# A change to a kernel

A Trainium2 kernel in raw Bass. Each change is traced through the code before it is run; then its result is given, and at the end why.

## The inputs

From the reference program:

~~~python
kernel_name = 'mk_early_fusion_d2_tok_img256_r4_3bea68'
~~~

The reference program's inputs, by name, type and shape:

~~~text
x: float32 [8, 3, 128, 128]
txt: float32 [8, 128, 64]
L0_tok_Wp: float32 [768, 64]
L0_tok_bp: float32 [64]
L0_tok_W1: float32 [2, 64]
L0_tok_b1: float32 [64]
L0_tok_W2: float32 [64, 64]
L0_tok_b2: float32 [64]
L0_attn_W_alpha: float32 [64, 64]
L0_attn_W_beta: float32 [64, 64]
L0_attn_W_unary: float32 [64, 64]
L0_attn_b_unary: float32 [64]
L0_attn_W_r: float32 [64, 64]
L0_ffn_ln1_w: float32 [64]
L0_ffn_ln2_w: float32 [64]
L0_ffn_wq: float32 [64, 64]
L0_ffn_wk: float32 [32, 64]
L0_ffn_wv: float32 [32, 64]
L0_ffn_wo: float32 [64, 64]
L0_ffn_router_w: float32 [8, 64]
L0_ffn_w1: float32 [8, 170, 64]
L0_ffn_w2: float32 [8, 64, 170]
L0_ffn_w3: float32 [8, 170, 64]
L1_attn_Wt: float32 [64, 32]
L1_attn_Wx: float32 [32, 64]
L1_attn_bh: float32 [32]
L1_attn_Wa: float32 [32, 1]
L1_attn_ba: float32 [1]
L1_ffn_Wr: float32 [64, 8]
L1_ffn_br: float32 [8]
L1_ffn_W1: float32 [8, 64, 128]
L1_ffn_b1: float32 [8, 128]
L1_ffn_W2: float32 [8, 128, 64]
L1_ffn_b2: float32 [8, 64]
L1_ffn_gamma: float32 [64]
L1_ffn_beta: float32 [64]
~~~

## The kernel

This version passes the check below. Parts that the changes do not touch are left out, as marked.

~~~python
from contextlib import ExitStack
import numpy as np
import concourse.bass as bass
from concourse import mybir
ALU = mybir.AluOpType
ACT = mybir.ActivationFunctionType
F32 = mybir.dt.float32
BF16 = mybir.dt.bfloat16
X = mybir.AxisListType.X
B = 8
CH, HW, PS = 3, 128, 16
NPS = HW // PS
NPATCH = NPS * NPS
TXT = 128
N = NPATCH + TXT
D = 64
P = N // 2
NT = 2 * B
TOK = B * N
KC = CH * PS * PS // 128
PAIRS = B // 2
CW = 2 * N
NH, NKV, HD = 4, 2, 16
NE, HID = 8, 170
HALL = NE * HID
MT = -(-HALL // 128)
MPAD = MT * 128
U = 32
IB = 128 // U
NCH = P // IB
RND = 8
FE = 128
CAP = float(-(-TOK * 5 // (4 * 8)))
NEG = -1e30
QK = (5, 0)
FILLS = 13
RSQ = {}
_at = 0
for _name, _n in (("z1", PAIRS), ("z2", PAIRS), ("xn", 1), ("xr", 1), ("z3", PAIRS), ("z4", PAIRS), ("y", PAIRS)):
    RSQ[_name] = _at
    _at += _n
W64 = {}
_at = 0
for _name, _n in (("Wa", D), ("Wb", D), ("Wu", D + 1), ("WrT", D), ("ln1", 1), ("ln2", 1),
                  ("q", 128), ("k", 128), ("ks", 128), ("v", NKV * HD),
# ... lines 46 to 52 left out
for _name, _n in (("ident", 128), ("qtab", N), ("cos", N), ("sin", N), ("head", NH), ("rank", NE), ("wo", D),
                  ("w2", MT * D), ("was", RND * U), ("ba", 1), ("bh", 1), ("gamma", D), ("beta", D),
                  ("e2", NE * D)):
# ... lines 56 to 58 left out
def early_fusion(nc, patches, wpatch, txt, w64_d, e1row, tok66, tok3, c128_d, b2_d, idb_d, sel_d, rep_d, mask_d, hot_d, out):
    qrows = nc.dram_tensor("qrows", (2, B, 3, P, U), BF16, kind="Internal").ap()
    with ExitStack() as ctx:
        def sb(name, shape, dt=F32):
            return ctx.enter_context(nc.sbuf_tensor(name, shape, dt))
        S = {n: ctx.enter_context(nc.semaphore(n)) for n in (
            "ld_x", "ld_txt", "ld_w64", "ld_row", "ld_c", "ld_tok", "ld_b", "ld_b2", "ld_hot", "st_q", "ld_q0", "ld_q", "st_out",
            "filled", "gc_ready", "gt_ready", "lnw_ready", "rep_ready",
            "dve", "ctr", "var", "veps", "rstd", "fo",
            "hid_mm", "hid", "emb_mm", "emb", "embT", "h0",
            "gmm",
            "z1", "zT_mm", "zT", "gv_mm", "v_sb", "zv_mm", "zv", "p_mm", "p_sb", "lo_mm", "hz1", "h1",
            "xn", "z2", "xT_mm", "xT", "v_mm", "vall", "qk_mm", "rope_cs", "keys", "headq", "vb", "s_mm", "nmax", "p_exp", "pnorm",
            "pt_mm", "pt_sb", "y_mm", "y_sb", "pr_mm", "x2",
            "xr", "rT_mm", "rT", "lg_mm", "lg_max", "lg_exp", "wp3", "wT_mm", "wT", "up_mm", "silu", "bw", "hh",
            "dn_mm", "ym", "ymT_mm", "h2",
            "z3", "aT_mm", "aT", "q_mm", "k_mm", "qp", "kb", "kp", "bld_mm", "tanh", "al_mm", "al_sb", "amax", "aexp", "pn",
            "pt2_mm", "pt2", "c_mm", "h3",
            "z4", "fT_mm", "fT", "msum", "rl_mm", "rl_max", "rl_exp", "ld_mm", "r2max", "r2exp", "e2exp",
            "wd", "zb", "wdT_mm", "wdT", "b2w_mm", "dg", "wB_mm", "bB_mm", "wbc", "w2s", "e1_mm", "gelu", "e2_mm", "oT",
            "o_mm", "y_out")}
        w64 = sb("w64", [128, NW64])
        c128 = sb("c128", [128, NC128])
        xP = sb("xP", [128, KC, B * NPATCH])
        wpT = sb("wpT", [128, KC, D])
        t66 = sb("t66", [D + 2, D])
# ... lines 85 to 90 left out
        GT = sb("GT", [D, D])
        GC = sb("GC", [128, 2 * D])
        def w(name, lo=0, hi=None):
            at, n = W64[name]
            return w64[:, at + lo:at + (n if hi is None else hi)]
        def c(name):
            at, n = C128[name]
            return c128[:, at:at + n]
        ident = c("ident")
        H = sb("H", [P, NT, D])
        Z = sb("Z", [P, NT, D])
        Y = sb("Y", [P, NT, D])
        XN = sb("XN", [P, NT, D])
        HZ = sb("HZ", [P, NT, D])
        V = XN
        stat = sb("stat", [P, NT, 6])
        mv = sb("mv", [P, NT, 2])
        rstd = sb("rstd", [P, NT])
        mhalf = sb("mhalf", [P, NT])
        r2 = sb("r2", [P, NT])
        dg = sb("dg", [P, NT])
        TA = sb("TA", [128, TOK])
        TB = sb("TB", [128, TOK])
        embS = sb("embS", [D, B * NPATCH])
        ZV = sb("ZV", [D, B * D])
        PB = sb("PB", [128, B, D])
        Vall = sb("Vall", [P, NT, NKV, 2 * HD])
        Vb = sb("Vb", [P, 4, NKV, 2 * HD])
        headq = sb("headq", [128, NH, CW])
        SP_ = sb("SP_", [128, 2, 2, NH, 3 * P])
# ... lines 121 to 124 left out
        PT = SP_[0:P, 1]
        yT = sb("yT", [128, CW])
        ones = sb("ones", [128, 128])
# ... lines 128 to 136 left out
        QA = up_sb[:, :, :, :].rearrange("p a b n -> p (a b n)")[:, 0:TOK]
# ... lines 138 to 142 left out
        RH = sb("RH", [3 * U + 6, B, 2, N], BF16)
        LQ_ = sb("LQ_", [128, B, NCH, 128], BF16)
        LQ = LQ_[0:3 * U + 6]
        TH = SP_[:, :, :, :, :].rearrange("p a b c d -> p (a b c d)")[:, 0:12 * CW].rearrange("p (s j n) -> p s j n", s=4, j=3)
        AL = headq[:, 0, :].rearrange("p (a n) -> p a n", a=2)
# ... lines 148 to 150 left out
        rt = sb("rt", [B, 16, NE])
        rs = sb("rs", [B, 24])
        wdT = sb("wdT", [NE, B])
        b2w = sb("b2w", [B, D])
        dgw = Vall[0:B].rearrange("p t k e -> p (t k e)")[:, 0:B * (NE + D)]
        wBC = sb("wBC", [128, B, NE])
        bBC = HZ[:, 8:16, :]
        W2S = SP_[:, :, :, :, :].rearrange("p a b c d -> p (a b c d)")[:, 0:B * NE * D].rearrange(
            "p (b e d) -> p b e d", b=B, e=NE)
        G1 = LQ_[:, :, :, :].rearrange("p b c q -> p (b c q)").bitcast(F32).rearrange(
            "p (g e n) -> p g e n", g=PAIRS, e=NE)
        oT = headq[:, 2, :].rearrange("p (s n) -> p s n", s=2)
        ps = ctx.enter_context(nc.psum_tensor("ps", [128, 8, 512], F32))
        def bank(i, rows, *dims):
            n = 1
            for x in dims:
                n *= x
            v = ps[0:rows, i, 0:n]
            if len(dims) == 2:
                v = v.rearrange("p (a b) -> p a b", a=dims[0])
            if len(dims) == 3:
                v = v.rearrange("p (a b c) -> p a b c", a=dims[0], b=dims[1])
            return v
        def mm(out_, lhsT, rhs, start=True, stop=True, **k):
            return nc.tensor.matmul(out_, lhsT, rhs, start=start, stop=stop, **k)
        def bc(ap, n):
            return ap.unsqueeze(2).to_broadcast([ap.shape[0], ap.shape[1], n])
        def after(eng, name, n):
            if not isinstance(n, int) or n > 0:
                eng.wait_ge(S[name], n)
        block = ctx.enter_context(nc.Block())
        @block.sync
        def _(sp):
            for k in range(KC):
                sp.dma_start(xP[:, k, :], patches[:, k, :]).then_inc(S["ld_x"], 16)
            sp.dma_start(c128[:, :], c128_d).then_inc(S["ld_c"], 16)
            sp.wait_ge(S["qp"], 1)
            for half in range(2):
                sp.dma_start(qrows[half].rearrange("b a p u -> p (b a) u"),
                             qp[:, half, :, :, :].rearrange("p b a u -> p (b a) u")).then_inc(S["st_q"], 16)
            sp.wait_ge(S["st_q"], 32)
            for b in range(B):
                for half in range(2):
                    row = 3 * U + 3 * half
                    sp.dma_start(LQ[row:row + 3, b, :, :].rearrange("o c q -> o (c q)"),
                                 qrows[half, b].rearrange("a p u -> a (p u)")).then_inc(S["ld_q" if b else "ld_q0"], 16)
            for g in range(PAIRS):
                sp.wait_ge(S["y_out"], g + 1)
                for i in range(2):
                    sp.dma_start(out[2 * g:2 * g + 2, i * P:(i + 1) * P, :].rearrange("b p d -> p b d"),
                                 Y[:, 4 * g + i:4 * g + 4:2, :]).then_inc(S["st_out"], 16)
            sp.wait_ge(S["st_out"], 32 * PAIRS)
        @block.gpsimd
        def _(pool):
            pool.dma_start(idb[:, :], idb_d).then_inc(S["ld_b"], 16)
            pool.dma_start(rep[:, :], rep_d).then_inc(S["ld_b"], 16)
            pool.dma_start(sel[:, :], sel_d).then_inc(S["ld_b"], 16)
            pool.dma_start(mask[:, :], mask_d).then_inc(S["ld_b"], 16)
            pool.dma_start(RH[3 * U:3 * U + 6, :, :, :], hot_d).then_inc(S["ld_hot"], 16)
            fills = [(w64[D:128, :], 0.0), (GC[D:128, :], 0.0), (PB[D:128, :, :], 0.0), (TB[D:128, :], 0.0),
                     (ms[D:128, :], 0.0), (TA[D:128, :], 0.0),
                     (TA[D:D + 1, :], 1.0), (TB[D:D + 1, :], 1.0), (ms[D:D + 1, :], 1.0), (hid[D:D + 2, :], 1.0),
                     (ones[:, :], 1.0), (mhalf[:, :], -0.5), (Vall[:, :, :, :], 0.0)]
            for n, (ap, value) in enumerate(fills):
                if n:
                    pool.wait_ge(S["filled"], n)
                nc.gpsimd.memset(ap, value).then_inc(S["filled"], 1)
            pool.wait_ge(S["filled"], FILLS)
            pool.dma_start(w64[D:D + 1, W64["e1"][0]:NW64], e1row).then_inc(S["ld_row"], 16)
            def rsqrt(n, out_, in_, eps):
                pool.wait_ge(S["var"], n)
                nc.gpsimd.tensor_scalar(out_, in_, eps, None, ALU.add).then_inc(S["veps"], 1)
                pool.wait_ge(S["veps"], n)
                half = mhalf[:, 0:out_.shape[1]]
                nc.gpsimd.tensor_tensor(out_, out_, half, ALU.pow).then_inc(S["rstd"], 1)
            def layer_rstd(name, c):
                rsqrt(RSQ[name] + c + 1, rstd[:, 4 * c:4 * c + 4], mv[:, 4 * c:4 * c + 4, 1], 1e-5)
            for g in range(PAIRS):
                layer_rstd("z1", g)
            pool.wait_ge(S["z1"], PAIRS)
            nc.gpsimd.tensor_tensor(HZ[:, :, :], H[:, :, :], Z[:, :, :], ALU.add).then_inc(S["hz1"], 1)
            for g in range(PAIRS):
                layer_rstd("z2", g)
            rsqrt(RSQ["xn"] + 1, r2[:, :], r2[:, :], 1e-6)
            for g in range(PAIRS):
                pool.wait_ge(S["rope_cs"], g + 1)
                nc.gpsimd.tensor_tensor(TB[:, g * CW:(g + 1) * CW], kcs[:, 0, :], kcs[:, 1, :], ALU.add
                                        ).then_inc(S["keys"], 1)
            def head_queries(g):
                after(pool, "s_mm", g * 2)
                nc.gpsimd.tensor_tensor(headq[:, :, :], QA[:, bass.ds(g * CW, CW)].unsqueeze(1).to_broadcast([128, NH, CW]),
                                        bc(c("head"), CW), ALU.mult).then_inc(S["headq"], 1)
            pool.wait_ge(S["keys"], PAIRS)
            head_queries(0)
            with pool.Fori(1, PAIRS) as g:
                head_queries(g)
            rsqrt(RSQ["xr"] + 1, r2[:, :], r2[:, :], 1e-6)
            for name in ("z3", "z4", "y"):
                for g in range(PAIRS):
                    layer_rstd(name, g)
        @block.scalar
        def _(act):
            act.dma_start(wpT[:, :, :], wpatch).then_inc(S["ld_tok"], 16)
            act.dma_start(t66[:, :], tok66).then_inc(S["ld_tok"], 16)
            act.dma_start(t3[:, :], tok3).then_inc(S["ld_tok"], 16)
            act.dma_start(w64[0:D, :], w64_d).then_inc(S["ld_w64"], 16)
            act.dma_start(H[NPATCH:P, 0:NT:2, :], txt[:, 0:P - NPATCH, :].rearrange("b p d -> p b d")
# ... lines 258 to 270 left out
            def feature_major(dst, done, ready):
                for g in range(PAIRS):
                    act.wait_ge(done, g + 1)
                    nc.scalar.copy(dst[0:D, g * CW:(g + 1) * CW], bank(g, D, CW)).then_inc(ready, 1)
# ... lines 275 to 313 left out
            def silus(g):
                for m in range(MT):
                    rows = min(128, HALL - 128 * m)
                    act.wait_ge(S["up_mm"], g * MT + (m + 1))
                    after(act, "bw", g * MT + max(m - 1, 0))
                    nc.scalar.activation(silu[0:rows, m % 2, :], ps[0:rows, 3 * (m % 2), 0:CW],
                                         ACT.Silu).then_inc(S["silu"], 1)
                    if m == 1 and not isinstance(g, int):
                        out_ready(g - 1)
            def out_ready(g):
                act.wait_ge(S["dn_mm"], g * MT + MT)
                nc.scalar.copy(ym[:, :], bank(6, 128, N)).then_inc(S["ym"], 1)
# ... lines 326 to 334 left out
            def softmax_exp(b):
                act.wait_ge(S["amax"], b + 1)
                nc.scalar.activation(AL[:, 0, :], AL[:, 0, :], ACT.Exp, bias=ast[:, 0, 1:2], accum_out=ast[:, 0, 2:3])
                nc.scalar.activation(AL[0:64, 1, :], AL[0:64, 1, :], ACT.Exp, bias=ast[0:64, 1, 1:2],
                                     accum_out=ast[0:64, 1, 2:3]).then_inc(S["aexp"], 1)
            def tanhs(b):
                for r in range(RND):
                    act.wait_ge(S["bld_mm"], b * RND + (r + 1))
                    after(act, "al_mm", b * RND + (r - 3))
                    nc.scalar.activation(TH[:, r % 4, :, :], ps[:, 3 * (r % 2):3 * (r % 2) + 3, 0:CW],
                                         ACT.Tanh).then_inc(S["tanh"], 1)
                    if r == 3 and b > 0:
                        softmax_exp(b - 1)
            tanhs(0)
            for b in range(1, B):
                tanhs(b)
            softmax_exp(B - 1)
            feature_major(TA, S["fT_mm"], S["fT"])
            def gelus(g):
                for e in range(NE):
                    act.wait_ge(S["e1_mm"], g * NE + (e + 1))
                    nc.scalar.activation(G1[:, g, e, :], ps[:, e % 4, 0:CW], ACT.Gelu).then_inc(S["gelu"], 1)
            act.wait_ge(S["rl_max"], 1)
            nc.scalar.activation(rt[:, 1, :], rt[:, 0, :], ACT.Exp, accum_out=rs[:, 1:2]).then_inc(S["rl_exp"], 1)
            gelus(0)
            act.wait_ge(S["r2max"], 1)
            nc.scalar.activation(rt[:, 4, :], rt[:, 3, :], ACT.Exp, accum_out=rs[:, 3:4]).then_inc(S["r2exp"], 1)
            gelus(1)
            act.wait_ge(S["e2exp"], 1)
            nc.scalar.activation(rs[:, 11:12], rs[:, 10:11], ACT.Exp).then_inc(S["e2exp"], 1)
            gelus(2)
            act.wait_ge(S["wdT_mm"], 1)
            nc.scalar.copy(wdT[:, :], bank(5, NE, B)).then_inc(S["wdT"], 1)
            act.wait_ge(S["b2w_mm"], 1)
            nc.scalar.copy(b2w[:, :], bank(6, B, D)).then_inc(S["wdT"], 1)
            gelus(3)
            act.wait_ge(S["bB_mm"], 1)
            nc.scalar.copy(bBC[:, :, :], bank(7, P, B, D)).then_inc(S["wbc"], 1)
            for g in range(PAIRS):
                act.wait_ge(S["e2_mm"], g + 1)
                after(act, "o_mm", g - 1)
                nc.scalar.copy(oT[:, g % 2, :], bank(4 + g % 2, 128, N)).then_inc(S["oT"], 1)
        @block.vector
        def _(dve):
            count = [0]
            def link(ins, base=0):
                count[0] += 1
                ins.then_inc(S["dve"], 1)
                dve.wait_ge(S["dve"], base + count[0])
            V_ = nc.vector
            def stats(src, name, g):
                for t in range(4 * g, 4 * g + 4):
                    last = V_.bn_stats(stat[:, t, :], src[:, t, :])
                link(last)
                for t in range(4 * g, 4 * g + 4):
                    last = V_.bn_aggr(mv[:, t, :], stat[:, t, :])
                last.then_inc(S["var"], 1)
            def centre(src, dst, name, g):
                dve.wait_ge(S["var"], RSQ[name] + g + 1)
                t = slice(4 * g, 4 * g + 4)
                V_.tensor_tensor(dst[:, t, :], src[:, t, :], bc(mv[:, t, 0], D), ALU.subtract).then_inc(S["ctr"], 1)
            def scaled(dst, name, g):
                dve.wait_ge(S["rstd"], RSQ[name] + g + 1)
                dve.wait_ge(S["ctr"], CTR[name] + g + 1)
                t = slice(4 * g, 4 * g + 4)
                return V_.tensor_tensor(dst[:, t, :], dst[:, t, :], bc(rstd[:, t], D), ALU.mult)
            CTR = {name: k * PAIRS for k, name in enumerate(("z1", "z2", "z3", "z4", "y"))}
            def norm(src, dst, name, done, chunks=range(PAIRS)):
                ready = []
                for g in chunks:
                    stats(src, name, g)
                    centre(src, dst, name, g)
                    if ready:
                        scaled(dst, name, ready[-1]).then_inc(S[done], 1)
                    ready.append(g)
                scaled(dst, name, ready[-1]).then_inc(S[done], 1)
# ... lines 411 to 420 left out
            dve.wait_ge(S["h0"], 1)
            dve.wait_ge(S["ld_txt"], 32)
            norm(H, Z, "z1", "z1")
            dve.wait_ge(S["z1"], PAIRS)
            for q in range(PAIRS):
                dve.wait_ge(S["v_sb"], q + 1)
# ... lines 427 to 434 left out
                                        ALU.subtract)
            link(last)
            dve.wait_ge(S["hz1"], 1)
            V_.scalar_tensor_tensor(H[:, :, :], Y[:, :, :], 1.0 / N, HZ[:, :, :], ALU.mult, ALU.add).then_inc(S["h1"], 1)
            dve.wait_ge(S["h1"], 1)
            norm(H, Z, "z2", "z2")
            dve.wait_ge(S["z2"], PAIRS)
            link(V_.tensor_tensor(r2[:, :], rstd[:, :], rstd[:, :], ALU.mult))
            V_.tensor_tensor(r2[:, :], r2[:, :], mv[:, :, 1], ALU.mult).then_inc(S["var"], 1)
            dve.wait_ge(S["rstd"], RSQ["xn"] + 1)
            V_.tensor_tensor(XN[:, :, :], Z[:, :, :], bc(r2[:, :], D), ALU.mult).then_inc(S["xn"], 1)
            for g in range(PAIRS):
                dve.wait_ge(S["qk_mm"], g + 1)
                after(dve, "keys", g)
                for j, (dst, tab) in enumerate(((QA[:, g * CW:(g + 1) * CW], "qtab"), (kcs[:, 0, :], "cos"),
                                                (kcs[:, 1, :], "sin"))):
                    last = V_.tensor_tensor(dst.rearrange("p (i n) -> p i n", i=2),
                                            ps[:, QK[g % 2] + j, 0:CW].rearrange("p (i n) -> p i n", i=2),
                                            c(tab).unsqueeze(1).to_broadcast([128, 2, N]), ALU.mult)
                last.then_inc(S["rope_cs"], 1)
            def maxima(g, i, base=0):
                dve.wait_ge(S["s_mm"], g * 2 + (i + 1))
                V_.tensor_reduce(nmx[:, i, 0, :], ps[0:P, 4 * i:4 * i + 4, 0:P], axis=X, op=ALU.max)
                link(V_.tensor_reduce(nmx[:, i, 1, :], ps[0:P, 4 * i:4 * i + 4, P:3 * P], axis=X, op=ALU.max), base)
                V_.tensor_scalar(nmx[:, i, :, :], nmx[:, i, :, :], -(HD ** -0.5), None, ALU.mult).then_inc(S["nmax"], 1)
            def divide(g, i, base=0):
                dve.wait_ge(S["p_exp"], g * 2 + (i + 1))
                link(V_.reciprocal(asum[:, i, :, :], asum[:, i, :, :]), base)
                V_.tensor_tensor(Pex[:, i, :, 0:P], Pex[:, i, :, 0:P], bc(asum[:, i, 0, :], P), ALU.mult)
                V_.tensor_tensor(Pex[:, i, :, P:3 * P], Pex[:, i, :, P:3 * P], bc(asum[:, i, 1, :], N),
                                 ALU.mult).then_inc(S["pnorm"], 1)
            def residual(g, i):
                dve.wait_ge(S["pr_mm"], g * 2 + (i + 1))
                V_.tensor_tensor(Y[:, bass.ds(g * 4 + 2 * i, 2), :], bank(4 * i + 2, P, 2, D),
                                 Z[:, bass.ds(g * 4 + 2 * i, 2), :], ALU.add).then_inc(S["x2"], 1)
# ... lines 470 to 472 left out
            CHB = 4
            def attend(g):
                count[0] = b0
                base = g * CHB
                divide(g, 0, base)
                divide(g, 1, base)
                for i in range(2):
                    residual(g, i)
                    maxima(g + 1, i, base)
                assert count[0] - b0 == CHB
# ... lines 483 to 493 left out
            V_.tensor_scalar(r2[:, :], r2[:, :], 1.0 / D, None, ALU.mult).then_inc(S["var"], 1)
            dve.wait_ge(S["rstd"], RSQ["xr"] + 1)
            V_.tensor_tensor(XN[:, :, :], Y[:, :, :], bc(r2[:, :], D), ALU.mult).then_inc(S["xr"], 1)
# ... lines 497 to 505 left out
            def first_max(src, dst, s):
                link(V_.tensor_reduce(s, src, axis=X, op=ALU.max))
                link(V_.tensor_tensor(dst, src, bc(s, NE), ALU.is_equal))
                link(V_.tensor_tensor(dst, dst, rank, ALU.mult))
                link(V_.tensor_reduce(s, dst, axis=X, op=ALU.max))
                link(V_.tensor_tensor(dst, dst, bc(s, NE), ALU.is_equal))
# ... lines 512 to 520 left out
            def split3(src, hi, mid, lo, rest):
                link(V_.tensor_copy(hi, src))
                link(V_.tensor_tensor(rest, src, hi, ALU.subtract))
                link(V_.tensor_copy(mid, rest))
                return V_.tensor_tensor(lo, rest, mid, ALU.subtract)
            split3(pr[:, :, :], wp3[:, :, 0, :], wp3[:, :, 1, :], wp3[:, :, 2, :], lg[:, :, :]).then_inc(S["wp3"], 1)
            def add_mixture(g):
                dve.wait_ge(S["ymT_mm"], g + 1)
                V_.tensor_tensor(H[:, bass.ds(g * 4, 4), :].rearrange("p (i h) d -> p i h d", i=2),
                                 H[:, bass.ds(g * 4, 4), :].rearrange("p (i h) d -> p i h d", i=2),
                                 bank(7, P, 2, 2, D).rearrange("p h i d -> p i h d"), ALU.add).then_inc(S["h2"], 1)
# ... lines 532 to 563 left out
                def seen(ap):
                    return ap[:, cols].rearrange("p (b n) -> p b n", b=2)
# ... lines 566 to 620 left out
            V_.tensor_scalar(rt[:, 2, :], rt[:, 1, :], rs[:, 1:2], None, ALU.mult).then_inc(S["wd"], 1)
# ... lines 622 to 631 left out
            def first_max8(src, dst, s):
                link(V_.tensor_reduce(s, src, axis=X, op=ALU.max))
                link(V_.tensor_scalar(dst, src, s, None, ALU.is_equal))
                link(V_.tensor_tensor(dst, dst, c("rank")[0:B], ALU.mult))
                link(V_.tensor_reduce(rs[:, 4:5], dst, axis=X, op=ALU.max))
                link(V_.tensor_scalar(dst, dst, rs[:, 4:5], None, ALU.is_equal))
# ... lines 638 to 643 left out
            link(V_.scalar_tensor_tensor(rt[:, 11, :], rt[:, 10, :], rs[:, 11:12], rt[:, 8, :], ALU.mult, ALU.add))
            link(V_.reciprocal(rs[:, 12:13], rs[:, 12:13]))
            V_.tensor_scalar(rt[:, 12, :], rt[:, 11, :], rs[:, 12:13], None, ALU.mult).then_inc(S["wd"], 1)
            dve.wait_ge(S["wd"], 2)
            eye = ident[0:B, 0:B]
            V_.tensor_tensor(dgw[:, 0:B * NE].rearrange("p (b e) -> p b e", b=B),
                             rt[:, 12, :].unsqueeze(1).to_broadcast([B, B, NE]), bc(eye, NE), ALU.mult)
            dve.wait_ge(S["wdT"], 2)
            V_.tensor_tensor(dgw[:, B * NE:].rearrange("p (b e) -> p b e", b=B),
                             b2w[:, :].unsqueeze(1).to_broadcast([B, B, D]), bc(eye, D), ALU.mult).then_inc(S["dg"], 1)
            dve.wait_ge(S["wB_mm"], 1)
            V_.tensor_copy(wBC[:, :, :], bank(6, 128, B, NE)).then_inc(S["wbc"], 1)
            dve.wait_ge(S["wbc"], 2)
            for i in range(B):
                V_.tensor_tensor(W2S[:, i, :, :], c("e2").rearrange("p (e d) -> p e d", e=NE),
                                 bc(wBC[:, i, :], D), ALU.mult).then_inc(S["w2s"], 1)
                if i == 1:
                    V_.tensor_tensor(Z[:, :, :].rearrange("p (b h) d -> p b h d", h=2),
                                     Z[:, :, :].rearrange("p (b h) d -> p b h d", h=2),
                                     bBC.unsqueeze(2).to_broadcast([P, B, 2, D]), ALU.add)
                    V_.tensor_tensor(H[:, :, :], H[:, :, :], c("beta")[0:P].unsqueeze(1).to_broadcast([P, NT, D]),
                                     ALU.add).then_inc(S["zb"], 1)
            dve.wait_ge(S["zb"], 1)
            def last_norm(g):
                t = slice(4 * g, 4 * g + 4)
                link(scaled(Y, "y", g))
                link(V_.tensor_tensor(Y[:, t, :], Y[:, t, :], c("gamma")[0:P].unsqueeze(1).to_broadcast([P, 4, D]),
                                      ALU.mult))
                V_.tensor_tensor(Y[:, t, :], Y[:, t, :], H[:, t, :], ALU.add).then_inc(S["y_out"], 1)
            for g in range(PAIRS):
                dve.wait_ge(S["o_mm"], g + 1)
                V_.tensor_tensor(Y[:, 4 * g:4 * g + 4, :].rearrange("p (i h) d -> p i h d", i=2),
                                 Z[:, 4 * g:4 * g + 4, :].rearrange("p (i h) d -> p i h d", i=2),
                                 bank(6 + g % 2, P, 2, 2, D).rearrange("p h i d -> p i h d"), ALU.add).then_inc(S["fo"], 1)
                dve.wait_ge(S["fo"], g + 1)
                stats(Y, "y", g)
                centre(Y, Y, "y", g)
                if g:
                    last_norm(g - 1)
            last_norm(PAIRS - 1)
        @block.tensor
        def _(pe):
            pe.wait_ge(S["ld_tok"], 48)
            mm(bank(0, D, NPATCH), t3[:, 0:D], t3[:, D:]).then_inc(S["hid_mm"], 1)
            pe.wait_ge(S["ld_w64"], 16)
            mm(bank(1, D, D), w("Wa")[0:D], w("Wb")[0:D])
            mm(bank(2, D + 1, D), w("Wu")[0:D], w("WrT")[0:D])
            mm(bank(3, D, D), w("Wb")[0:D], w("Wa")[0:D]).then_inc(S["gmm"], 1)
            for k in range(KC):
                pe.wait_ge(S["ld_x"], 16 * KC) if k == 0 else None
                mm(bank(4, D, B * NPATCH), wpT[:, k, :], xP[:, k, :], start=(k == 0), stop=False)
            pe.wait_ge(S["hid"], 1)
            pe.wait_ge(S["filled"], FILLS)
            mm(bank(4, D, B, NPATCH), t66[:, :], hid[:, :].unsqueeze(1).to_broadcast([D + 2, B, NPATCH]),
               start=False, stop=True).then_inc(S["emb_mm"], 1)
            pe.wait_ge(S["emb"], 1)
            pe.wait_ge(S["ld_c"], 16)
            for b in range(B):
                last = nc.tensor.transpose(bank(5, NPATCH, B, D)[:, b, :], embS[:, b * NPATCH:(b + 1) * NPATCH],
                                           ident[0:D, 0:D])
            last.then_inc(S["embT"], 1)
            def transposes(src, ready, done, each=True):
                for g in range(PAIRS):
                    pe.wait_ge(ready, g + 1 if each else 1)
                    for t in range(4):
                        last = nc.tensor.transpose(bank(g, D, 4, P)[:, t, :], src[:, 4 * g + t, :], ident[0:P, 0:P])
                    last.then_inc(done, 1)
# ... lines 711 to 728 left out
            for q in range(2):
                for t in range(8):
                    a = (8 * q + t) * P
                    last = mm(bank(2 + q, P, 8, D)[:, t, :], TA[:, a:a + P], PB[:, (8 * q + t) // 2, :])
                last.then_inc(S["lo_mm"], 1)
            pe.wait_ge(S["lnw_ready"], 1)
            transposes(XN, S["xn"], S["xT_mm"], each=False)
            pe.wait_ge(S["xT"], PAIRS)
            pe.wait_ge(S["ld_b"], 64)
            for g in range(PAIRS):
                for t in range(4 * g, 4 * g + 4):
                    last = mm(bank(4, P, NT, NKV * HD)[:, t, :], TB[:, t * P:(t + 1) * P], w("v"))
                if g == PAIRS - 1:
                    last.then_inc(S["v_mm"], 1)
                after(pe, "rope_cs", g - 1)
                for j, name in enumerate(("q", "k", "ks")):
                    last = mm(ps[:, QK[g % 2] + j, 0:CW], w(name), TB[:, g * CW:(g + 1) * CW])
                last.then_inc(S["qk_mm"], 1)
            def scores(g, i):
                if i == 0:
                    pe.wait_ge(S["headq"], g + 1)
                after(pe, "x2", g * 2 + (i - 1))
                for h in range(NH):
                    for t in range(2):
                        a = i * N + t * P
                        mm(ps[0:P, 4 * i + h, t * P:t * P + (t + 1) * P], headq[:, h, a:a + P],
                           TB[:, bass.ds(g * CW + i * N, (t + 1) * P)], stop=False, skip_group_check=True)
                        last = mm(ps[0:P, 4 * i + h, 2 * t * P:(2 * t + 1) * P], idb[0:P, 0:P], mask[:, :],
                                  start=False, skip_group_check=True)
                last.then_inc(S["s_mm"], 1)
            def probs_to_keys(g, i):
                pe.wait_ge(S["pnorm"], g * 2 + (i + 1))
                for h in range(NH):
                    for at in (0, P, 2 * P):
                        last = nc.tensor.transpose(ps[0:P, 4 * i + h, at:at + P], Pex[:, i, h, at:at + P],
                                                   ident[0:P, 0:P])
                last.then_inc(S["pt_mm"], 1)
# ... lines 766 to 784 left out
            def attend(g):
                probs_to_keys(g, 0)
                weigh(g, 0)
                probs_to_keys(g, 1)
                scores(g + 1, 0)
                weigh(g, 1)
                scores(g + 1, 1)
# ... lines 792 to 809 left out
            def up(g, m):
                rows = min(128, HALL - 128 * m)
                bk = 3 * (m % 2)
                before = g * MT + max(m - 1, 0)
                rhs = TA[:, bass.ds(g * CW, CW)]
                after(pe, "silu", before)
                mm(ps[0:rows, bk, 0:CW], w("w1", 128 * m, 128 * m + rows), rhs)
                after(pe, "bw", before)
                mm(ps[0:rows, bk + 1, 0:CW], w("w3", 128 * m, 128 * m + rows), rhs)
            def spread_weights(g, m):
                rows = min(128, HALL - 128 * m)
                mm(ps[0:rows, 3 * (m % 2) + 2, 0:CW], sel[:, 128 * m:128 * m + rows],
                   wT[:, bass.ds(g * CW, CW)]).then_inc(S["up_mm"], 1)
            def down(g, m):
                rows = min(128, HALL - 128 * m)
                pe.wait_ge(S["hh"], g * MT + (m + 1))
                if m == 0:
                    after(pe, "ym", g)
                w2 = c("w2").rearrange("p (m d) -> p m d", m=MT)[0:rows, m, :]
                for i in range(2):
                    last = mm(ps[64 * i:64 * i + 64, 6, 0:N], w2, hh[0:rows, m % 2, i * N:(i + 1) * N],
                              start=(m == 0), stop=(m == MT - 1), skip_group_check=True)
                last.then_inc(S["dn_mm"], 1)
            def to_tokens(g):
                pe.wait_ge(S["ym"], g + 1)
                for t in range(2):
                    last = nc.tensor.transpose(bank(7, P, 2, 2 * D)[:, t, :], ym[:, t * P:(t + 1) * P], ident)
                last.then_inc(S["ymT_mm"], 1)
# ... lines 838 to 869 left out
            def build(b, r):
                after(pe, "tanh", b * RND + (r - 1))
                for j in range(3):
                    last = mm(ps[:, 3 * (r % 2) + j, 0:CW],
                              LQ[:, bass.ds(b, 1), RND * j + r, :].rearrange("p o q -> p (o q)"),
                              RH[:, bass.ds(b, 1), :, :].rearrange("p o s n -> p (o s n)"))
                last.then_inc(S["bld_mm"], 1)
            def contract(b, r):
                pe.wait_ge(S["tanh"], b * RND + (r + 1))
                if r == 0:
                    after(pe, "al_sb", b)
                for j in range(3):
                    for s in range(2):
                        n = j + 3 * s
                        last = mm(ps[32 * (n % 4):32 * (n % 4) + 32, 6, N * (n // 4):N * (n // 4) + N], was[:, r, :],
                                  TH[:, r % 4, j, s * N:(s + 1) * N], start=(r == 0 and n < 4), stop=(r == RND - 1),
                                  skip_group_check=True)
                last.then_inc(S["al_mm"], 1)
            def keys_first(b):
                pe.wait_ge(S["pn"], b + 1)
                for t in range(2):
                    nc.tensor.transpose(bank(7, P, 2, N)[:, t, 0:128], AL[:, 0, t * P:(t + 1) * P], ident)
                    last = nc.tensor.transpose(bank(7, P, 2, N)[:, t, 128:N], AL[0:64, 1, t * P:(t + 1) * P],
                                               ident[0:64, 0:64])
                last.then_inc(S["pt2_mm"], 1)
            def values(b):
                pe.wait_ge(S["pt2"], b + 1)
                for q in range(2):
                    for t in range(2):
                        last = mm(bank(7, P, 2, D)[:, q, :], PT2[:, t, q * P:(q + 1) * P],
                                  Z[:, bass.ds(b * 2 + t, 1), :].rearrange("p o d -> p (o d)"),
                                  start=(t == 0), stop=(t == 1))
                last.then_inc(S["c_mm"], 1)
            def image(b):
# ... lines 904 to 908 left out
                if b == 1:
                    pe.wait_ge(S["ld_q"], 32 * (B - 1))
                for r in range(RND):
                    build(b, r)
# ... lines 913 to 922 left out
                image(b)
            contract(B - 1, RND - 2)
            contract(B - 1, RND - 1)
            keys_first(B - 1)
            values(B - 1)
            transposes(Z, S["z4"], S["fT_mm"])
            def hidden(g):
                for e in range(NE):
                    after(pe, "gelu", g * NE + (e - 3))
                    mm(ps[:, e % 4, 0:CW], w("e1", e * FE, (e + 1) * FE), TA[:, g * CW:(g + 1) * CW]
                       ).then_inc(S["e1_mm"], 1)
            pe.wait_ge(S["ld_row"], 16)
            pe.wait_ge(S["msum"], 1)
            mm(bank(4, B, NE), ms[:, :], w("wr")).then_inc(S["rl_mm"], 1)
            hidden(0)
            pe.wait_ge(S["wd"], 1)
            mm(bank(5, B, NE), ones[0:B, 0:B], rt[:, 2, :]).then_inc(S["ld_mm"], 1)
            hidden(1)
            hidden(2)
            pe.wait_ge(S["wd"], 2)
            nc.tensor.transpose(bank(5, NE, B), rt[:, 12, :], ident[0:B, 0:B]).then_inc(S["wdT_mm"], 1)
            pe.wait_ge(S["wdT"], 1)
            pe.wait_ge(S["ld_b2"], 16)
            mm(bank(6, B, D), wdT[:, :], b2s[:, :]).then_inc(S["b2w_mm"], 1)
            hidden(3)
            pe.wait_ge(S["dg"], 1)
            mm(bank(6, 128, B * NE), ones[0:B, :], dgw[:, 0:B * NE]).then_inc(S["wB_mm"], 1)
            mm(bank(7, P, B * D), ones[0:B, 0:P], dgw[:, B * NE:]).then_inc(S["bB_mm"], 1)
            pe.wait_ge(S["wbc"], 2)
            def mix(g):
                after(pe, "oT", g - 1)
                for i in range(2):
                    pe.wait_ge(S["w2s"], g * 2 + i + 1)
                    for e in range(NE):
                        last = mm(ps[64 * i:64 * i + 64, 4 + g % 2, 0:N], W2S[:, 2 * g + i, e, :],
                                  G1[:, g, e, i * N:(i + 1) * N],
                                  start=(e == 0), stop=(e == NE - 1), skip_group_check=True)
                last.then_inc(S["e2_mm"], 1)
            def mixed_to_tokens(g):
                pe.wait_ge(S["oT"], g + 1)
                after(pe, "fo", g - 1)
                for t in range(2):
                    last = nc.tensor.transpose(bank(6 + g % 2, P, 2, 2 * D)[:, t, :], oT[:, g % 2, t * P:(t + 1) * P],
                                               ident)
                last.then_inc(S["o_mm"], 1)
            pe.wait_ge(S["gelu"], PAIRS * NE)
            for g in range(PAIRS):
                mix(g)
# ... lines 971 to 973 left out
_ARGS = ("patches", "wpatch", "txt", "w64", "e1row", "tok66", "tok3", "c128", "b2", "idb", "sel", "rep", "mask", "hot")
def _layout(x, txt, L0_tok_Wp, L0_tok_bp, L0_tok_W1, L0_tok_b1, L0_tok_W2, L0_tok_b2, L0_attn_W_alpha,
# ... lines 976 to 981 left out
    def zeros(*s):
        return np.zeros(s, f)
# ... lines 984 to 987 left out
    def heads(wt, per, halves):
        o = zeros(D, 128)
        for h in range(NH):
            rows = wt[(h // per) * HD:(h // per + 1) * HD]
            for n, swap in enumerate(halves):
                at = 32 * h + n * HD
                o[:, at:at + HD] = (np.concatenate([rows[HD // 2:], rows[:HD // 2]]) if swap else rows).T
        return o
# ... lines 996 to 1011 left out
    cos = np.tile(np.cos(ang), (half, 1))
    sin = np.tile(np.sin(ang) * np.where(np.arange(HD) < HD // 2, -1, 1)[:, None], (half, 1))
# ... lines 1014 to 1043 left out
def kernel(**inputs):
# ... lines 1045 to 1049 left out
    for name in _ARGS:
        arrays[f"in_{name}_dram"] = d[name]
        args.append(nc.dram_tensor(f"in_{name}_dram", d[name].shape, mybir.dt.from_np(d[name].dtype),
                                   kind="ExternalInput").ap())
    args.append(nc.dram_tensor("out_dram", (B, N, D), F32, kind="ExternalOutput").ap())
# ... lines 1055 to 1058 left out
~~~

## The check

Each version is built for the chip and then run in the instruction-level simulator with its race detector on. The run must end, and the outputs must be finite and agree with the reference within bounds. A version can fail by a data race, a semaphore race, a deadlock, NaN or inf, wrong values, a read of memory that it has not written, or a refusal by the build. The simulator fills memory that was never written with NaN and refuses most reads of bytes that still belong to an earlier tile.

## Change 1, to the kernel above

~~~diff
--- before.py
+++ after.py
@@ -36,7 +36,7 @@
 FILLS = 13
 RSQ = {}
 _at = 0
-for _name, _n in (("z1", PAIRS), ("z2", PAIRS), ("xn", 1), ("xr", 1), ("z3", PAIRS), ("z4", PAIRS), ("y", PAIRS)):
+for _name, _n in (("z1", PAIRS), ("z2", PAIRS), ("xn", PAIRS), ("xr", 1), ("z3", PAIRS), ("z4", PAIRS), ("y", PAIRS)):
     RSQ[_name] = _at
     _at += _n
 W64 = {}
@@ -62,20 +62,20 @@
         def sb(name, shape, dt=F32):
             return ctx.enter_context(nc.sbuf_tensor(name, shape, dt))
         S = {n: ctx.enter_context(nc.semaphore(n)) for n in (
-            "ld_x", "ld_txt", "ld_w64", "ld_row", "ld_c", "ld_tok", "ld_b", "ld_b2", "ld_hot", "st_q", "ld_q0", "ld_q", "st_out",
+            "ld_x0", "ld_x1", "ld_txt", "ld_w64", "ld_row", "ld_c", "ld_tok", "ld_b", "ld_b2", "ld_hot", "st_q", "ld_q0", "ld_q", "st_out",
             "filled", "gc_ready", "gt_ready", "lnw_ready", "rep_ready",
             "dve", "ctr", "var", "veps", "rstd", "fo",
             "hid_mm", "hid", "emb_mm", "emb", "embT", "h0",
             "gmm",
             "z1", "zT_mm", "zT", "gv_mm", "v_sb", "zv_mm", "zv", "p_mm", "p_sb", "lo_mm", "hz1", "h1",
-            "xn", "z2", "xT_mm", "xT", "v_mm", "vall", "qk_mm", "rope_cs", "keys", "headq", "vb", "s_mm", "nmax", "p_exp", "pnorm",
+            "xn", "rr", "z2", "xT_mm", "xT", "v_mm", "vall", "qk_mm", "rope_cs", "keys", "headq", "vb", "s_mm", "nmax", "p_exp", "pnorm",
             "pt_mm", "pt_sb", "y_mm", "y_sb", "pr_mm", "x2",
             "xr", "rT_mm", "rT", "lg_mm", "lg_max", "lg_exp", "wp3", "wT_mm", "wT", "up_mm", "silu", "bw", "hh",
             "dn_mm", "ym", "ymT_mm", "h2",
             "z3", "aT_mm", "aT", "q_mm", "k_mm", "qp", "kb", "kp", "bld_mm", "tanh", "al_mm", "al_sb", "amax", "aexp", "pn",
             "pt2_mm", "pt2", "c_mm", "h3",
             "z4", "fT_mm", "fT", "msum", "rl_mm", "rl_max", "rl_exp", "ld_mm", "r2max", "r2exp", "e2exp",
-            "wd", "zb", "wdT_mm", "wdT", "b2w_mm", "dg", "wB_mm", "bB_mm", "wbc", "w2s", "e1_mm", "gelu", "e2_mm", "oT",
+            "wd", "zb", "hb", "wdT_mm", "wdT", "b2w_mm", "dg", "wB_mm", "bB_mm", "wbc", "w2s", "e1_mm", "gelu", "e2_mm", "oT",
             "o_mm", "y_out")}
         w64 = sb("w64", [128, NW64])
         c128 = sb("c128", [128, NC128])
@@ -182,7 +182,7 @@
         @block.sync
         def _(sp):
             for k in range(KC):
-                sp.dma_start(xP[:, k, :], patches[:, k, :]).then_inc(S["ld_x"], 16)
+                sp.dma_start(xP[:, k, :], patches[:, k, :]).then_inc(S["ld_x0" if k < KC // 2 else "ld_x1"], 16)
             sp.dma_start(c128[:, :], c128_d).then_inc(S["ld_c"], 16)
             sp.wait_ge(S["qp"], 1)
             for half in range(2):
@@ -231,7 +231,8 @@
             nc.gpsimd.tensor_tensor(HZ[:, :, :], H[:, :, :], Z[:, :, :], ALU.add).then_inc(S["hz1"], 1)
             for g in range(PAIRS):
                 layer_rstd("z2", g)
-            rsqrt(RSQ["xn"] + 1, r2[:, :], r2[:, :], 1e-6)
+            for g in range(PAIRS):
+                rsqrt(RSQ["xn"] + g + 1, r2[:, 4 * g:4 * g + 4], r2[:, 4 * g:4 * g + 4], 1e-6)
             for g in range(PAIRS):
                 pool.wait_ge(S["rope_cs"], g + 1)
                 nc.gpsimd.tensor_tensor(TB[:, g * CW:(g + 1) * CW], kcs[:, 0, :], kcs[:, 1, :], ALU.add
@@ -350,8 +351,8 @@
                 tanhs(b)
             softmax_exp(B - 1)
             feature_major(TA, S["fT_mm"], S["fT"])
-            def gelus(g):
-                for e in range(NE):
+            def gelus(g, experts=range(NE)):
+                for e in experts:
                     act.wait_ge(S["e1_mm"], g * NE + (e + 1))
                     nc.scalar.activation(G1[:, g, e, :], ps[:, e % 4, 0:CW], ACT.Gelu).then_inc(S["gelu"], 1)
             act.wait_ge(S["rl_max"], 1)
@@ -362,14 +363,16 @@
             gelus(1)
             act.wait_ge(S["e2exp"], 1)
             nc.scalar.activation(rs[:, 11:12], rs[:, 10:11], ACT.Exp).then_inc(S["e2exp"], 1)
-            gelus(2)
+            gelus(2, range(6))
             act.wait_ge(S["wdT_mm"], 1)
             nc.scalar.copy(wdT[:, :], bank(5, NE, B)).then_inc(S["wdT"], 1)
+            gelus(2, range(6, NE))
             act.wait_ge(S["b2w_mm"], 1)
             nc.scalar.copy(b2w[:, :], bank(6, B, D)).then_inc(S["wdT"], 1)
-            gelus(3)
+            gelus(3, range(3))
             act.wait_ge(S["bB_mm"], 1)
-            nc.scalar.copy(bBC[:, :, :], bank(7, P, B, D)).then_inc(S["wbc"], 1)
+            nc.scalar.copy(bBC[:, :, :], bank(6, P, B, D)).then_inc(S["wbc"], 1)
+            gelus(3, range(3, NE))
             for g in range(PAIRS):
                 act.wait_ge(S["e2_mm"], g + 1)
                 after(act, "o_mm", g - 1)
@@ -438,11 +441,18 @@
             V_.scalar_tensor_tensor(H[:, :, :], Y[:, :, :], 1.0 / N, HZ[:, :, :], ALU.mult, ALU.add).then_inc(S["h1"], 1)
             dve.wait_ge(S["h1"], 1)
             norm(H, Z, "z2", "z2")
-            dve.wait_ge(S["z2"], PAIRS)
-            link(V_.tensor_tensor(r2[:, :], rstd[:, :], rstd[:, :], ALU.mult))
-            V_.tensor_tensor(r2[:, :], r2[:, :], mv[:, :, 1], ALU.mult).then_inc(S["var"], 1)
-            dve.wait_ge(S["rstd"], RSQ["xn"] + 1)
-            V_.tensor_tensor(XN[:, :, :], Z[:, :, :], bc(r2[:, :], D), ALU.mult).then_inc(S["xn"], 1)
+            for g in range(PAIRS):
+                t = slice(4 * g, 4 * g + 4)
+                dve.wait_ge(S["z2"], g + 1)
+                V_.tensor_tensor(r2[:, t], rstd[:, t], rstd[:, t], ALU.mult).then_inc(S["rr"], 1)
+            for g in range(PAIRS):
+                t = slice(4 * g, 4 * g + 4)
+                dve.wait_ge(S["rr"], g + 1)
+                V_.tensor_tensor(r2[:, t], r2[:, t], mv[:, t, 1], ALU.mult).then_inc(S["var"], 1)
+            for g in range(PAIRS):
+                t = slice(4 * g, 4 * g + 4)
+                dve.wait_ge(S["rstd"], RSQ["xn"] + g + 1)
+                V_.tensor_tensor(XN[:, t, :], Z[:, t, :], bc(r2[:, t], D), ALU.mult).then_inc(S["xn"], 1)
             for g in range(PAIRS):
                 dve.wait_ge(S["qk_mm"], g + 1)
                 after(dve, "keys", g)
@@ -647,40 +657,61 @@
             dve.wait_ge(S["wd"], 2)
             eye = ident[0:B, 0:B]
             V_.tensor_tensor(dgw[:, 0:B * NE].rearrange("p (b e) -> p b e", b=B),
-                             rt[:, 12, :].unsqueeze(1).to_broadcast([B, B, NE]), bc(eye, NE), ALU.mult)
+                             rt[:, 12, :].unsqueeze(1).to_broadcast([B, B, NE]), bc(eye, NE), ALU.mult).then_inc(S["dg"], 1)
+            V_.tensor_tensor(H[:, :, :], H[:, :, :], c("beta")[0:P].unsqueeze(1).to_broadcast([P, NT, D]),
+                             ALU.add).then_inc(S["hb"], 1)
+            dve.wait_ge(S["wB_mm"], 1)
+            link(V_.tensor_copy(wBC[:, :, :], bank(7, 128, B, NE)))
+            def scale_weights(b):
+                V_.tensor_tensor(W2S[:, b, :, :], c("e2").rearrange("p (e d) -> p e d", e=NE),
+                                 bc(wBC[:, b, :], D), ALU.mult).then_inc(S["w2s"], 1)
+            scale_weights(0)
+            scale_weights(1)
             dve.wait_ge(S["wdT"], 2)
             V_.tensor_tensor(dgw[:, B * NE:].rearrange("p (b e) -> p b e", b=B),
                              b2w[:, :].unsqueeze(1).to_broadcast([B, B, D]), bc(eye, D), ALU.mult).then_inc(S["dg"], 1)
-            dve.wait_ge(S["wB_mm"], 1)
-            V_.tensor_copy(wBC[:, :, :], bank(6, 128, B, NE)).then_inc(S["wbc"], 1)
-            dve.wait_ge(S["wbc"], 2)
-            for i in range(B):
-                V_.tensor_tensor(W2S[:, i, :, :], c("e2").rearrange("p (e d) -> p e d", e=NE),
-                                 bc(wBC[:, i, :], D), ALU.mult).then_inc(S["w2s"], 1)
-                if i == 1:
-                    V_.tensor_tensor(Z[:, :, :].rearrange("p (b h) d -> p b h d", h=2),
-                                     Z[:, :, :].rearrange("p (b h) d -> p b h d", h=2),
-                                     bBC.unsqueeze(2).to_broadcast([P, B, 2, D]), ALU.add)
-                    V_.tensor_tensor(H[:, :, :], H[:, :, :], c("beta")[0:P].unsqueeze(1).to_broadcast([P, NT, D]),
-                                     ALU.add).then_inc(S["zb"], 1)
+            for b in range(2, B):
+                scale_weights(b)
+            dve.wait_ge(S["wbc"], 1)
+            V_.tensor_tensor(Z[:, :, :].rearrange("p (b h) d -> p b h d", h=2),
+                             Z[:, :, :].rearrange("p (b h) d -> p b h d", h=2),
+                             bBC.unsqueeze(2).to_broadcast([P, B, 2, D]), ALU.add).then_inc(S["zb"], 1)
             dve.wait_ge(S["zb"], 1)
-            def last_norm(g):
-                t = slice(4 * g, 4 * g + 4)
-                link(scaled(Y, "y", g))
-                link(V_.tensor_tensor(Y[:, t, :], Y[:, t, :], c("gamma")[0:P].unsqueeze(1).to_broadcast([P, 4, D]),
-                                      ALU.mult))
-                V_.tensor_tensor(Y[:, t, :], Y[:, t, :], H[:, t, :], ALU.add).then_inc(S["y_out"], 1)
-            for g in range(PAIRS):
+            dve.wait_ge(S["hb"], 1)
+            def with_residual(g):
                 dve.wait_ge(S["o_mm"], g + 1)
                 V_.tensor_tensor(Y[:, 4 * g:4 * g + 4, :].rearrange("p (i h) d -> p i h d", i=2),
                                  Z[:, 4 * g:4 * g + 4, :].rearrange("p (i h) d -> p i h d", i=2),
                                  bank(6 + g % 2, P, 2, 2, D).rearrange("p h i d -> p i h d"), ALU.add).then_inc(S["fo"], 1)
-                dve.wait_ge(S["fo"], g + 1)
-                stats(Y, "y", g)
-                centre(Y, Y, "y", g)
+            def marked(ins):
+                count[0] += 1
+                ins.then_inc(S["dve"], 1)
+                return count[0]
+            for g in range(PAIRS + 1):
+                old = slice(4 * g - 4, 4 * g)
+                if g < PAIRS:
+                    with_residual(g)
                 if g:
-                    last_norm(g - 1)
-            last_norm(PAIRS - 1)
+                    n_scaled = marked(scaled(Y, "y", g - 1))
+                if g < PAIRS:
+                    dve.wait_ge(S["fo"], g + 1)
+                    for t in range(4 * g, 4 * g + 4):
+                        last = V_.bn_stats(stat[:, t, :], Y[:, t, :])
+                    n_stats = marked(last)
+                if g:
+                    dve.wait_ge(S["dve"], n_scaled)
+                    n_gamma = marked(V_.tensor_tensor(Y[:, old, :], Y[:, old, :],
+                                                      c("gamma")[0:P].unsqueeze(1).to_broadcast([P, 4, D]), ALU.mult))
+                if g < PAIRS:
+                    dve.wait_ge(S["dve"], n_stats)
+                    for t in range(4 * g, 4 * g + 4):
+                        last = V_.bn_aggr(mv[:, t, :], stat[:, t, :])
+                    last.then_inc(S["var"], 1)
+                if g:
+                    dve.wait_ge(S["dve"], n_gamma)
+                    V_.tensor_tensor(Y[:, old, :], Y[:, old, :], H[:, old, :], ALU.add).then_inc(S["y_out"], 1)
+                if g < PAIRS:
+                    centre(Y, Y, "y", g)
         @block.tensor
         def _(pe):
             pe.wait_ge(S["ld_tok"], 48)
@@ -690,7 +721,10 @@
             mm(bank(2, D + 1, D), w("Wu")[0:D], w("WrT")[0:D])
             mm(bank(3, D, D), w("Wb")[0:D], w("Wa")[0:D]).then_inc(S["gmm"], 1)
             for k in range(KC):
-                pe.wait_ge(S["ld_x"], 16 * KC) if k == 0 else None
+                if k == 0:
+                    pe.wait_ge(S["ld_x0"], 16 * (KC // 2))
+                if k == KC // 2:
+                    pe.wait_ge(S["ld_x1"], 16 * (KC - KC // 2))
                 mm(bank(4, D, B * NPATCH), wpT[:, k, :], xP[:, k, :], start=(k == 0), stop=False)
             pe.wait_ge(S["hid"], 1)
             pe.wait_ge(S["filled"], FILLS)
@@ -732,7 +766,7 @@
                     last = mm(bank(2 + q, P, 8, D)[:, t, :], TA[:, a:a + P], PB[:, (8 * q + t) // 2, :])
                 last.then_inc(S["lo_mm"], 1)
             pe.wait_ge(S["lnw_ready"], 1)
-            transposes(XN, S["xn"], S["xT_mm"], each=False)
+            transposes(XN, S["xn"], S["xT_mm"])
             pe.wait_ge(S["xT"], PAIRS)
             pe.wait_ge(S["ld_b"], 64)
             for g in range(PAIRS):
@@ -926,8 +960,8 @@
             keys_first(B - 1)
             values(B - 1)
             transposes(Z, S["z4"], S["fT_mm"])
-            def hidden(g):
-                for e in range(NE):
+            def hidden(g, experts=range(NE)):
+                for e in experts:
                     after(pe, "gelu", g * NE + (e - 3))
                     mm(ps[:, e % 4, 0:CW], w("e1", e * FE, (e + 1) * FE), TA[:, g * CW:(g + 1) * CW]
                        ).then_inc(S["e1_mm"], 1)
@@ -938,16 +972,19 @@
             pe.wait_ge(S["wd"], 1)
             mm(bank(5, B, NE), ones[0:B, 0:B], rt[:, 2, :]).then_inc(S["ld_mm"], 1)
             hidden(1)
-            hidden(2)
+            hidden(2, range(6))
             pe.wait_ge(S["wd"], 2)
             nc.tensor.transpose(bank(5, NE, B), rt[:, 12, :], ident[0:B, 0:B]).then_inc(S["wdT_mm"], 1)
+            hidden(2, range(6, NE))
+            pe.wait_ge(S["dg"], 1)
+            mm(bank(7, 128, B * NE), ones[0:B, :], dgw[:, 0:B * NE]).then_inc(S["wB_mm"], 1)
             pe.wait_ge(S["wdT"], 1)
             pe.wait_ge(S["ld_b2"], 16)
             mm(bank(6, B, D), wdT[:, :], b2s[:, :]).then_inc(S["b2w_mm"], 1)
-            hidden(3)
-            pe.wait_ge(S["dg"], 1)
-            mm(bank(6, 128, B * NE), ones[0:B, :], dgw[:, 0:B * NE]).then_inc(S["wB_mm"], 1)
-            mm(bank(7, P, B * D), ones[0:B, 0:P], dgw[:, B * NE:]).then_inc(S["bB_mm"], 1)
+            hidden(3, range(3))
+            pe.wait_ge(S["dg"], 2)
+            mm(bank(6, P, B * D), ones[0:B, 0:P], dgw[:, B * NE:]).then_inc(S["bB_mm"], 1)
+            hidden(3, range(3, NE))
             pe.wait_ge(S["wbc"], 2)
             def mix(g):
                 after(pe, "oT", g - 1)
~~~

### Trace

**Step 1. The hunks in order.**
- `RSQ` gives "xn" PAIRS (4) slots, so the "xr", "z3", "z4" and "y" bases rise by 3.
- The semaphore list splits `ld_x` into `ld_x0`/`ld_x1` and adds `rr` and `hb`.
- The sync queue sends the six `xP` loads to `ld_x0` (k=0..2) and `ld_x1` (k=3..5).
- Pool runs four `rsqrt` calls on `r2[:, 4g:4g+4]`.
- ACT splits `gelus(2)` and `gelus(3)`. It copies `bBC` from bank 6 instead of bank 7 and increments `wbc`.
- Vector builds `r2` and `XN` per chunk, through `rr`, `var` and `xn`.
- The Vector tail splits `dg` into two increments and moves `H += beta` under `hb`. The `wBC` copy reads bank 7 and is chained with `link`. `W2S`, `zb` and the last norm are reordered.
- PE gets two `ld_x` waits, `transposes(XN...)` with `each=True`, split `hidden(2)` and `hidden(3)`, and `wB_mm` in bank 7 and `bB_mm` in bank 6.

**Step 2. Patch loads.** `KC = 3*16*16//128 = 6`. At k=0 PE waits for `ld_x0 >= 48`, and three loads give 48. At k=3 it waits for `ld_x1 >= 48`, again from three loads. Each wait asks for the full total of its semaphore, so partial engine counts of several DMAs cannot meet it early.

**Step 3. `var` and `rstd` numbering.** The order is z1 at 0..3, z2 at 4..7, xn at 8..11, xr at 12, z3 at 13..16, z4 at 17..20, y at 21..24. Pool's added loop waits for `var` 9, 10, 11 and 12, and Vector's second loop supplies exactly four increments. `rsqrt(RSQ["xr"] + 1, ...)` then waits for 13, which the single xr increment supplies. The counts stay in step.

**Step 4. Chunked `r2`.** Does `r2[:, t]` read `rstd` early? `dve.wait_ge(S["z2"], g + 1)` follows a `scaled` that itself waited for `rstd`. The multiply by `mv` waits for `rr >= g + 1`, which closes the same-engine read after write. Pool's in-place add waits for `var`, its pow waits for `veps`, and the `XN` product waits for `rstd` 9 to 12. At g=3 these are `z2 >= 4`, `rr >= 4` and `rstd >= 12`. The slices are disjoint between chunks.

**Step 5. Transposes of `XN`.** With `each=True`, PE waits for `xn >= g + 1`, and four increments arrive. Banks 2 and 3 held the `lo_mm` output. Vector reaches the first `xn` only after `h1`, and hence after it consumed them. The PSUM reuse is ordered.

**Step 6. Expert loop, group 2.** `hidden(2, range(6))` issues e=0..5, waiting for `gelu` up to 16+2=18. ACT runs `gelus(2, range(6))` and brings `gelu` to 22. PE waits for `wd >= 2` and transposes into bank 5, then issues e=6 and 7 (waits 19 and 20). ACT takes `wdT_mm`, copies `wdT` and runs experts 6 and 7. No cycle arises here.

**Step 7. `dg`, banks 7 and 6.** Vector, after `wd >= 2`, writes the first part of `dgw` and increments `dg` to 1. PE then runs `wB_mm` into bank 7. Next it waits for `wdT >= 1`, and `b2w_mm` goes to bank 6. ACT copies bank 6 and raises `wdT` to 2. Vector, after `wB_mm`, copies bank 7 to `wBC`. `link` waits for it, with the count base carried on from earlier links, and `scale_weights(0)` and `scale_weights(1)` follow. It then waits for `wdT >= 2` and increments `dg` to 2.

PE issues `hidden(3, range(3))`, waits for `dg >= 2`, and writes bank 6. Could that overwrite `b2w` before ACT reads it? `dg` 2 follows `wdT` 2, which follows the ACT copy. ACT meanwhile runs `gelus(3, range(3))` and waits for `bB_mm`. This stretch completes.

**Step 8. `H += beta` early.** The add in place stands before the `W2S` work and signals `hb`. The last norm waits for `dve.wait_ge(S["hb"], 1)` before reading `H`. The printed later reader is the `Y + H` line, behind that wait.

**Step 9. Who raises `wbc`?** The removed line was
`V_.tensor_copy(wBC[:, :, :], bank(6, 128, B, NE)).then_inc(S["wbc"], 1)`.
Its replacement is `link(V_.tensor_copy(wBC[:, :, :], bank(7, 128, B, NE)))`, and `link` increments `S["dve"]` only. The remaining producer is ACT's
`nc.scalar.copy(bBC[:, :, :], bank(6, P, B, D)).then_inc(S["wbc"], 1)`, executed once. The total is 1.

The consumers are Vector's new `dve.wait_ge(S["wbc"], 1)`, which passes, and PE's unchanged
`pe.wait_ge(S["wbc"], 2)`, which stands just before `mix`. It is a context line in the last hunk, so the 2 is still in force.

Could an unprinted line add another increment? The former code had exactly the two printed producers for its waits at 2, one from each engine at this phase. The names around `wbc` in the tail are printed on ACT, Vector and PE alike. Nothing printed supplies a second count.

**Step 10. Following the block.** PE issues `hidden(3, range(3, NE))`, ACT finishes `gelu` at 32, and PE stops at `wbc >= 2` with the semaphore at 1. No `mix` issues, so `e2_mm` stays 0 and ACT stops at `act.wait_ge(S["e2_mm"], 1)`. Vector completes `W2S` and `zb`, enters `with_residual(0)` and stops at `o_mm >= 1`. Pool stops in `layer_rstd("y", 0)` at `var` 22. The sync queue stops at `y_out >= 1`. None of these can raise `wbc`.

**Step 11. The rest of the tail.** In the last norm, trip g=0 does residual, stats, aggregation and centre. Trip g=1 scales group 0 after `rstd` 22 and `ctr` 17, then gamma after `n_scaled`, then adds `H` after `n_gamma`. Trip g=4 only finishes group 3. `centre` waits for `var`, which covers `mv`. `marked` waits are on completed counts of one engine. This part is sound but is never reached past its first wait.

**Step 12. Weighing.** The only fault found is the missing second increment of `wbc`. It holds on every schedule, and no ordering or value fault was found before it. The forecast is a hang: PE at `pe.wait_ge(S["wbc"], 2)`, with the other four queues waiting behind it.

Verdict before the run: it deadlocks (chance of passing: 2 in 100).

### Result

The version deadlocked.

~~~text
DeadlockException: Deadlock detected!
simulate(): machine quiescent with 26 timeline(s) still parked — deadlock:
  core 0 I-1819: parked on SemWait { wait: SyncWait { sync_type: semaphore, id: 228, ant_name: Some("o_mm"), wait_mode: sem_ge_imm, wait_value: Some(1), wait_reg: None }, receive_overhead_ns: 7 }
  core 0 I-240: parked on SemWait { wait: SyncWait { sync_type: semaphore, id: 121, ant_name: Some("var"), wait_mode: sem_ge_imm, wait_value: Some(22), wait_reg: None }, receive_overhead_ns: 35 }
[cut]
~~~

## Trying a fix

Step 9 found this fault. The printed parks, `o_mm` at 1 (Vector) and `var` at 22 (Pool), are step 10's consequences; PE's entry is cut. PE must ask for one `wbc`; restoring Vector's increment would let `dve.wait_ge(S["wbc"], 1)` pass before `bBC` is written.

~~~diff
--- before.py
+++ after.py
@@ -986,5 +986,5 @@
             mm(bank(6, P, B * D), ones[0:B, 0:P], dgw[:, B * NE:]).then_inc(S["bB_mm"], 1)
             hidden(3, range(3, NE))
-            pe.wait_ge(S["wbc"], 2)
+            pe.wait_ge(S["wbc"], 1)
             def mix(g):
                 after(pe, "oT", g - 1)
~~~

ACT's one increment now meets the wait, after its read of bank 6. Vector's read of bank 7 needs no count there: `link` holds the scaling until `wBC` is copied, and `mix` waits for `w2s` before `mixed_to_tokens` can rewrite that bank. The remaining risk is a fault in the regrouped last norm, which the hang hid, or in a left-out line; its printed counts agree, so passing is likely. Chance of passing: 92 in 100.

The patched version passed the check.

The run confirms that one `wbc` increment is enough for PE's wait; the patched version was not run on a chip. The patch cures the fault and gives up no part of the change. Another place, not run, was Vector: a restored increment with its own wait raised to 2 as well, so that it still covered `bBC`. The other hunks passed together; no run tested one alone.

## Why change 1 failed

The deciding rule comes from the code's arithmetic: a wait for 2 on a semaphore that gets one increment is never met. Before the change, two increments, one from Vector and one from ACT, matched the waits at 2 on both Vector and PE. The Trainium skill, in "Debugging Trainium Hangs", lists an unsatisfiable set of semaphore waits as a cause of hangs, so a chip would hang as well (not run).

The trace in hindsight. The forecast was right. Step 9 decided it by listing the producers of `wbc`, and step 10 held in what it said of the waits behind PE. Step 9 rested partly on the left-out lines holding no other `wbc` increment, and step 7 on the `link` count carried from partly unprinted lines. The hang of the failing version and the pass of the patched version, which differ in PE's wait alone, settle the first for the simulator; the pass bears out the second there. The trace named no second fault, and none showed once the hang was gone.

To carry over. When an increment is added, removed or moved to another semaphore, recount the total of each semaphore concerned and compare it with the waits in every engine, including unchanged waits that appear only as context in the diff.
